# A change to a kernel

A Trainium2 kernel in raw Bass. Each change is traced through the code before it is run; then its result is given, and at the end why.

## The inputs

The reference program's inputs, by name, type and shape:

~~~text
x: float32 [6250, 256]
src: int32 [200000]
dst: int32 [200000]
edge_attr_128: float32 [200000, 128]
L0_gnn_W_edge: float32 [128, 256]
L0_gnn_b_edge: float32 [256]
L0_gnn_W1: float32 [256, 256]
L0_gnn_b1: float32 [256]
L0_gnn_W2: float32 [256, 256]
L0_gnn_b2: float32 [256]
L0_gnn_eps: float32 []
L0_gnn_gamma: float32 [256]
L0_gnn_beta: float32 [256]
L1_gnn_W: float32 [4, 256, 64]
L1_gnn_att: float32 [4, 128]
~~~

## The kernel

This version passes the check below. Parts that the changes do not touch are left out, as marked.

~~~python
from contextlib import ExitStack
import concourse.bass as bass
from concourse import mybir
ALU = mybir.AluOpType
ACT = mybir.ActivationFunctionType
AX = mybir.AxisListType
F32 = mybir.dt.float32
BF16 = mybir.dt.bfloat16
I32 = mybir.dt.int32
P = 128
NODES = 6250
EDGES = 200000
D = 256
HALF = D // P
EDGE_D = 128
HEADS = 4
HEAD_D = D // HEADS
J = 8
GROUP = P * J
GROUPS = -(-EDGES // GROUP)
EPAD = GROUPS * GROUP
RING = 4
ROUNDS = GROUPS // RING
PAIRS = J // 2
WIN = 128
ROW = D + HEADS
CHUNK = 448
CHUNKS = -(-NODES // CHUNK)
NPAD = CHUNK * CHUNKS
TAIL = NODES - CHUNK * (CHUNKS - 1)
TILES = 4
SUB = CHUNK // TILES
STEPS = CHUNKS // 2
ACC_W = NPAD + WIN
LINE = EPAD // P
BN_EPS = 1e-5
LN_EPS = 1e-5
SLOPE = 0.01
NEG = -1000.0
FAR = -1e30
TINY = 1e-37
FLOOR = -80.0
ES_LIMIT = 19.0
NEG_NEAR = -40.0
PARTS = 3
LAG = 3
WEIGHT_LOADS = 6
def build(nc, t):
    with ExitStack() as ctx:
        def sb(name, shape, dt=F32):
            return ctx.enter_context(nc.sbuf_tensor(name, shape, dt))
        def sem(name):
            return ctx.enter_context(nc.semaphore(name))
        def dram(name, shape, dt=F32):
            return nc.dram_tensor(name, shape, dt).ap()
# ... lines 56 to 64 left out
        edge_room = sb("edge_room", [P, ACC_W])
        edge_in = edge_room[:, 0:RING * GROUP].rearrange("p (r n) -> p r n", r=RING)
        den = edge_room[0:HEADS, :]
        onehot = sb("onehot", [P, 3, J, WIN])
# ... lines 69 to 83 left out
        part_i = sb("part_i", [P, 1], I32)
        part = sb("part", [P, 1])
        ones_row = sb("ones_row", [1, P])
        plan = sb("plan", [1, 3, GROUPS], I32)
# ... lines 88 to 134 left out
        def halves(ap):
            return ap.rearrange("p (k n) -> p k n", k=HALF)
        def carve(room):
            used = [0]
            def take(*shape):
                size = 1
                for n in shape:
                    size *= n
                ap = room[:, used[0]:used[0] + size]
                used[0] += size
                names = "abc"[:len(shape)]
                sizes = dict(zip(names, shape))
                return ap.rearrange(f"p ({' '.join(names)}) -> p {' '.join(names)}", **sizes) if len(shape) > 1 else ap
            return take
# ... lines 149 to 168 left out
        def acc_line(n):
            return flat[:, n * LINE * HEADS:(n + 1) * LINE * HEADS]
        def line_dst(n):
            return spare[:, n * LINE:(n + 1) * LINE].bitcast(I32)
# ... lines 173 to 179 left out
        def score_rows(n):
            return spare[:, n * J * HEADS:(n + 1) * J * HEADS]
        psum = ctx.enter_context(nc.psum_tensor("psum", [P, 8, 512], F32))
# ... lines 183 to 190 left out
        dst_in = sem("dst_in")
        passed = sem("passed")
        consts = sem("consts")
        acc_zeroed = sem("acc_zeroed")
        planned = sem("planned")
        class Layer:
            def __init__(self, n):
                s = lambda name: sem(f"{name}{n}")
                self.idx_in = [s(f"idx_in_{u}_") for u in range(RING)]
                self.rows_in = [s(f"rows_in_{u}_") for u in range(RING)]
                self.edge_in = [s(f"edge_in_{u}_") for u in range(RING)]
                self.edge_done, self.summed, self.msg_ready = s("edge_done"), s("summed"), s("msg_ready")
                self.onehot_ready, self.agg_ready, self.agg_copied = s("onehot"), s("agg"), s("aggc")
# ... lines 204 to 209 left out
                self.dst_in = [s(f"dst_in_{u}_") for u in range(2)] if n else []
        layer0, layer1 = Layer(0), Layer(1)
        half_done, added, bias_ready = sem("half_done"), sem("added"), sem("bias_ready")
        a_sum = sem("a_sum")
        def two(name):
            return [sem(f"{name}{b}_") for b in range(2)]
# ... lines 216 to 238 left out
        def rounds(eng, body, finish_nodes=None, ends=0, begun=False, peeled=0):
            def until(lo, hi):
                with eng.Fori(lo, hi) as n:
                    for u in range(RING):
                        body(n + 1, u, (n + 1) * RING + u)
            def end(n):
                return eng.value_load(node_ends[0:1, ends, bass.ds(n, 1)], min_val=0, max_val=ROUNDS - 1)
            if not begun:
                for u in range(RING):
                    body(0, u, u)
            if finish_nodes is None:
                until(0, ROUNDS - 1 - peeled)
                for n in range(ROUNDS - peeled, ROUNDS):
                    for u in range(RING):
                        body(n, u, n * RING + u)
                return
            chunks = eng.value_load(node_ends[0:1, ends, CHUNKS + 1:CHUNKS + 2], min_val=0, max_val=CHUNKS - 1)
            with eng.If(chunks > 0):
                with eng.Fori(0, chunks) as c:
                    lo, hi = end(c), end(c + 1)
                    with eng.If(hi > lo):
                        until(lo, hi)
                    finish_nodes(c, hi * RING + RING - 1)
            lo = end(chunks)
            with eng.If(lo < ROUNDS - 1):
                until(lo, ROUNDS - 1)
            return chunks
        def last_nodes(eng, finish_nodes, c0):
            with eng.If(c0 < CHUNKS - 1):
                with eng.Fori(c0, CHUNKS - 1) as c:
                    finish_nodes(c, GROUPS)
            finish_nodes(CHUNKS - 1, GROUPS)
        def filled(g):
            return -(-(EDGES - (GROUPS - 1) * GROUP) // J) if isinstance(g, int) and g == GROUPS - 1 else P
        def last_outputs(eng, first_part, rest, last, c0):
            with eng.If(c0 < CHUNKS - 1):
                with eng.Fori(c0, CHUNKS - 1) as c:
                    rest(c)
                    first_part(c + 1)
            last(CHUNKS - 1)
        def first_round(i):
            return isinstance(i, int) and i == 0
        def pass_loads(sp, L, layer, fast=False):
            again = int(layer == 1 and not fast)
            def load_ends(i, u, g):
                of_padding = isinstance(g, int) and g == GROUPS
                base = 0 if of_padding else sp.value_load(plan[0:1, 0, bass.ds(g, 1)], min_val=0, max_val=NODES)
                if not (first_round(i) and g < 2):
                    sp.wait_ge(L.spread_hot, g - 1)
                    sp.sem_inc(passed, 1)
                sp.dma_start(dst_t[:, u % 2, :], t["dst_jp"][g].to_broadcast([P, GROUP])).then_inc(L.dst_in[u % 2], 16)
                if not first_round(i):
                    sp.wait_ge(L.edge_done, g - RING + 1)
                sp.sem_inc(passed, 1)
                sp.dma_start(ed_win[:, u, :], ed_parts[bass.ds(base, WIN), :]).then_inc(L.ed_in[u], 16)
            def load_nodes(c, done):
                sp.wait_ge(a_pe1, HALF * c)
                sp.sem_inc(passed, 1)
                sp.dma_start(x_in[0], t["x_t"][:, :, bass.ds(c * CHUNK, CHUNK)]).then_inc(a_in, 16)
            def body(i, u, g):
                if layer == 0 and first_round(i):
                    return
                if not first_round(i):
                    sp.wait_ge(L.rows_in[u], 16 * J * (i + again))
                if not (fast and first_round(i)):
                    sp.dma_start(idx[:, u, :], t["src_idx"][g]).then_inc(L.idx_in[u], 16)
                if layer == 0:
                    sp.wait_ge(L.edge_done, PAIRS * (g - RING + 1))
                    sp.dma_start(edge_in[:, u, :], t["edge_t"][g]).then_inc(L.edge_in[u], 16)
                elif fast:
                    load_ends(i, u, g)
                else:
                    if not first_round(i):
                        sp.wait_ge(L.group_done, g - RING + 1)
                    sp.dma_start(expo[:, u, :], expo_tab[g]).then_inc(L.edge_in[u], 16)
            rounds(sp, body)
            if layer == 0:
# ... lines 316 to 323 left out
        def gather(L, table, width, u, count=P):
            for j in range(J):
                nc.gpsimd.indirect_dma_start(
                    rows[0:count, u, j, 0:width], None, table,
                    bass.IndirectOffsetOnAxis(ap=idx[0:count, u, j:j + 1], axis=0)).then_inc(L.rows_in[u], 16)
        def pass_gathers(pool, L, layer, begun=False):
            table, width = (t["x"], D) if layer == 0 else (z_tab, ROW)
            again = int(layer == 1 and not begun)
            def body(i, u, g):
                if not first_round(i):
                    pool.wait_ge(L.group_done, g - RING + 1)
                    pool.sem_inc(passed, 1)
                pool.wait_ge(L.idx_in[u], 16 * (i + again) + 16)
                if not first_round(i):
                    pool.sem_inc(passed, 1)
                gather(L, table, width, u, filled(g))
            rounds(pool, body, begun=begun, peeled=1)
        def turn(pe, L, dst_sem):
            pe.sem_inc(passed, 1)
            for k in range(HALF):
                last = pe.transpose(turn_ps[:, k * WIN:(k + 1) * WIN], agg_sb[:, k * P:(k + 1) * P],
                                    ident[:, :])
            if L is layer1:
                last = pe.transpose(turn_ps[0:HEADS, HALF * WIN:(HALF + 1) * WIN], agg_sb[:, D:ROW],
                                    ident[:, :])
            last.then_inc(dst_sem, 1)
# ... lines 350 to 373 left out
            def finish_nodes(c, done):
                act.wait_ge(const_in, 16 * WEIGHT_LOADS)
                for k in range(HALF):
                    act.wait_ge(a_pe1, 2 * c + k + 1)
                    act.activation(x_in[1][:, k, :], banks[bank1 + k][:, 0:CHUNK], ACT.Relu,
                                   bias=cols[:, 0, k:k + 1]).then_inc(a_act1, 1)
                act.wait_ge(a_pe2, c + 1)
                for k in range(HALF):
                    ins = act.activation(node_x[:, k, bass.ds(c * CHUNK, CHUNK)], banks[bank2 + k][:, 0:CHUNK],
                                         ACT.Identity, bias=cols[:, 1, k:k + 1])
                ins.then_inc(a_act2, 1)
            return finish_nodes
        def mlp_dve(dve, variant):
            prev = dve.alloc_register(f"prev_chunk{variant}")
            def statistics(c, n):
                for k in range(HALF):
                    dve.bn_stats(stats[:, k, bass.ds(c, 1), :].rearrange("p a s -> p (a s)"),
                                 node_x[:, k, bass.ds(c * CHUNK, n)])
            def finish_nodes(c, done):
                if isinstance(c, int):
                    dve.wait_ge(a_act2, c)
                    statistics(c - 1, CHUNK)
                    dve.wait_ge(a_act2, c + 1)
                    statistics(c, TAIL)
                else:
                    with dve.If(c > 0):
                        dve.wait_ge(a_act2, c)
                        dve.sem_inc(passed, 1)
                        dve.reg_mov(prev, c - 1)
                        statistics(dve.snap(prev, min_val=0, max_val=CHUNKS - 2), CHUNK)
            return finish_nodes
        def finish_nodes_pe(pe):
            def turn_tiles(x, out):
                for s in range(TILES):
                    for k in range(HALF):
                        last = pe.transpose(psum[0:SUB, out + s // 2, (s % 2) * D + k * P:(s % 2) * D + (k + 1) * P],
                                            x[:, k, s * SUB:(s + 1) * SUB], ident[:, :])
                    if out == 2 and s % 2 == 1:
                        last.then_inc(f_turn, 1)
                if out == 6:
                    last.then_inc(f_xt, 1)
            def turn_dens(x):
                pe.sem_inc(passed, 1)
                for s in range(TILES):
                    last = pe.transpose(turn_ps[0:SUB, s * HEADS:(s + 1) * HEADS], x[:, s * SUB:(s + 1) * SUB],
                                        ident[0:HEADS, 0:HEADS])
                last.then_inc(f_den, 1)
            def x_part(c):
                pe.wait_ge(f_copied, 3 * c + 1)
                pe.wait_ge(f_mv, c)
                turn_tiles(x_c, 6)
            def rest(c):
                pe.wait_ge(f_copied, 3 * c + 2)
                turn_dens(den_c)
                pe.wait_ge(f_copied, 3 * c + 3)
                turn_tiles(sums_c, 2)
                pe.wait_ge(f_read, c + 1)
            def last(c):
                pe.wait_ge(layer1.group_done, GROUPS)
                at = slice(c * CHUNK, (c + 1) * CHUNK)
                turn_dens(den[:, at])
                turn_tiles(acc[:, :, at], 2)
            return x_part, rest, last
        def finish_nodes_act(act, group_done):
            def x_part(c):
                act.wait_ge(f_turn, 2 * c)
                act.copy(x_c, node_x[:, :, bass.ds(c * CHUNK, CHUNK)]).then_inc(f_copied, 1)
            def deviation(c):
                act.activation(table_in[:, 0:1], ln_eps[:, :], ACT.Sqrt)
                act.wait_ge(f_mv, c + 1)
                act.activation(fin_s[0:SUB, :], fin_mv[0:SUB, :, 1], ACT.Sqrt, bias=ln_eps[0:SUB, :]).then_inc(f_std, 1)
                act.wait_ge(f_r, c + 1)
            def scale(tiles):
                for s in tiles:
                    ins = act.activation(out_c[0:SUB, s, :], out_c[0:SUB, s, :], ACT.Identity,
                                         bias=fin_m[0:SUB, s:s + 1], scale=fin_r[0:SUB, s:s + 1])
                ins.then_inc(f_nrm, 1)
            def store(c, tiles):
                act.wait_ge(f_nrm, c + 1)
                act.sem_inc(passed, 1)
                act.dma_start(t["out"][bass.ds(c * CHUNK, tiles * SUB), :].rearrange("(s p) c -> p s c", s=tiles),
                              out_c[0:SUB, 0:tiles, :]).then_inc(f_out, 16)
            def rest(c, done=GROUPS):
                at = bass.ds(c * CHUNK, CHUNK)
                act.wait_ge(group_done, done)
                act.copy(den_c, den[:, at]).then_inc(f_copied, 1)
                act.copy(sums_c, acc[:, :, at]).then_inc(f_copied, 1)
                deviation(c)
                scale(range(TILES))
                act.activation(table_in[:, 1:2], ln_eps[:, :], ACT.Exp)
                store(c, TILES)
            def last(c):
                deviation(c)
                scale(range(2))
                store(c, 2)
            return x_part, rest, last
        def finish_nodes_dve(dve):
            def x_part(c):
                at = c if isinstance(c, int) else bass.ds(c, 1)
                here = ln_mv[0:SUB, c, :, :] if isinstance(c, int) else ln_mv[0:SUB, at, :, :].rearrange(
                    "p c s q -> p (c s) q")
                dve.tensor_copy(fin_ln[0:SUB], here)
                dve.drain()
                dve.wait_ge(f_xt, c + 1)
                for s in range(TILES):
                    x = psum[0:SUB, 6 + s // 2, (s % 2) * D:(s % 2 + 1) * D]
                    dve.tensor_scalar(x, x, fin_ln[0:SUB, s, 0:1], fin_ln[0:SUB, s, 1:2], ALU.subtract, ALU.mult)
# ... lines 481 to 513 left out
            def last(c):
                normalise(c)
                for s in range(2, TILES):
                    dve.tensor_scalar(out_c[0:SUB, s, :], out_c[0:SUB, s, :], fin_r[0:SUB, s:s + 1],
                                      fin_m[0:SUB, s:s + 1], ALU.mult, ALU.add)
                dve.drain().then_inc(f_half, 1)
            return x_part, normalise, last
        def pass_matmuls(pe, L, layer, fast=False):
            if layer == 1:
                x_part, rest, last_part = finish_nodes_pe(pe)
                def finish_nodes(c, done):
                    x_part(c)
                    rest(c)
            else:
                finish_nodes = mlp_pe(pe, L.group_done)
            width = D if layer == 0 else ROW
            msgs = PAIRS if layer == 0 else 2
            def edge_products(i, u, g, pairs):
                for q in pairs:
                    if q == 0:
                        pe.wait_ge(L.edge_in[u], 16 * i + 16)
                    if not (first_round(i) and g == 0):
                        pe.wait_ge(L.summed, PAIRS * (g - 1) + q + 1)
                    for h in range(2):
                        j = 2 * q + h
                        out = banks[q][:, h * D:(h + 1) * D]
                        last = pe.matmul(out, edge_in[:, u, j * P:(j + 1) * P], w_edge[:, :], start=True, stop=True)
                    last.then_inc(L.edge_done, 1)
            def spread_ed(i, u, g):
                pe.wait_ge(L.spread_hot, g + 1)
                pe.wait_ge(L.ed_in[u % RING], 16 * (i + u // RING) + 16)
                for j in range(J):
                    last = pe.matmul(banks[0][:, j * PARTS * HEADS:(j + 1) * PARTS * HEADS],
                                     hot_t[:, j * P:(j + 1) * P], ed_win[:, u % RING, :], start=True, stop=True)
                last.then_inc(L.edge_done, 1)
            def sum_window(hot, u, dst_sem):
                for j in range(J):
                    last = pe.matmul(agg_ps[0:WIN, 0:width], onehot[:, hot, j, :], rows[:, u, j, 0:width],
                                     start=(j == 0), stop=(j == J - 1))
                last.then_inc(dst_sem, 1)
# ... lines 554 to 567 left out
            def sum_first(u, g):
                pe.wait_ge(L.onehot_ready, g + 1)
                pe.wait_ge(L.msg_ready, msgs * (g + 1))
                sum_window(u % 2, u, L.agg_ready)
            def turn_first(g, at_start):
                pe.wait_ge(L.agg_copied, g + 1)
                if not at_start:
                    pe.wait_ge(L.group_done, g)
                turn(pe, L, L.turned)
            def extras(u, g):
                windows = pe.value_load(plan[0:1, 1, bass.ds(g, 1)], min_val=1, max_val=CHUNKS * 8)
                before = pe.value_load(plan[0:1, 2, bass.ds(g, 1)], min_val=0, max_val=1 << 20)
                with pe.If(windows > 1):
                    with pe.Fori(1, windows) as k:
                        pe.wait_ge(L.x_onehot, before + k)
                        sum_window(2, u, L.x_agg)
                        pe.wait_ge(L.x_copied, before + k)
                        turn(pe, L, L.x_turned)
            def body(i, u, g):
                n = g if first_round(i) else RING
                if layer == 0:
                    edge_products(i, u, g, range(PAIRS - 1))
                if n >= 2 and not fast:
                    extras((u - 2) % RING, g - 2)
# ... lines 592 to 598 left out
                if layer == 0:
                    edge_products(i, u, g, range(PAIRS - 1, PAIRS))
                if n >= 1:
                    turn_first(g - 1, n == 1)
# ... lines 603 to 619 left out
        def pass_act(act, L, layer, fast=False):
            width = D if layer == 0 else ROW
            def copy_window(dst_sem):
                act.copy(agg_sb[:, 0:width], agg_ps[0:WIN, 0:width]).then_inc(dst_sem, 1)
            def copy_first(g, at_start):
                act.wait_ge(L.agg_ready, g + 1)
                if not at_start:
                    act.wait_ge(L.group_done, g)
                copy_window(L.agg_copied)
            def extras(g):
                windows = act.value_load(plan[0:1, 1, bass.ds(g, 1)], min_val=1, max_val=CHUNKS * 8)
                before = act.value_load(plan[0:1, 2, bass.ds(g, 1)], min_val=0, max_val=1 << 20)
                with act.If(windows > 1):
                    with act.Fori(1, windows) as k:
                        act.wait_ge(L.x_agg, before + k)
                        copy_window(L.x_copied)
            def body(i, u, g):
                start = first_round(i) and g == 0
                if layer == 0:
                    for q in range(PAIRS):
                        if q == 1 and not start:
                            copy_first(g - 1, first_round(i) and g == 1)
                        act.wait_ge(L.summed, PAIRS * g + q + 1)
                        pair = rows[:, u, 2 * q:2 * q + 2, 0:D]
                        act.activation(pair, pair, ACT.Relu).then_inc(L.msg_ready, 1)
                else:
                    if fast:
                        act.wait_ge(L.scored, g + 1)
                    else:
                        act.wait_ge(L.edge_in[u], 16 * i + 16)
                        act.wait_ge(L.rows_in[u], 16 * J * (i + 2))
                    ins = act.activation(rows[:, u, :, D:ROW], expo[:, u, :].rearrange("p (j h) -> p j h", j=J),
                                         ACT.Exp)
# ... lines 653 to 655 left out
                    if not start and not fast:
                        copy_first(g - 1, first_round(i) and g == 1)
                if not start and not fast:
                    extras(g - 1)
            if layer == 1:
                x_part, rest, last_part = finish_nodes_act(act, L.group_done)
                def finish_nodes(c, done):
                    x_part(c)
                    rest(c, done)
# ... lines 665 to 676 left out
        def pass_vector(dve, L, layer, fast=False):
            window_base = dve.alloc_register(f"window_base{layer}{fast}")
            def score_edges(i, u, g):
# ... lines 680 to 683 left out
                dve.drain()
                dve.wait_ge(L.rows_in[u], 16 * J * (i + 1))
                dve.tensor_tensor(js(score[:, 0, :]), js(score[:, 2, :]), rows[:, u, :, D:ROW], ALU.add)
                dve.tensor_scalar(score[:, 1, :], score[:, 2, :], es_top[:, 0:1], None, ALU.add)
# ... lines 688 to 694 left out
            def add_window(base):
                at = bass.ds(base, WIN)
                last = dve.tensor_tensor(acc[:, :, at], acc[:, :, at],
                                         turn_ps[:, 0:HALF * WIN].rearrange("p (k n) -> p k n", k=HALF), ALU.add)
                if layer == 1:
                    last = dve.tensor_tensor(den[:, at], den[:, at],
                                             turn_ps[0:HEADS, HALF * WIN:(HALF + 1) * WIN], ALU.add)
                return last
            def add_turned(base):
                at = bass.ds(base, WIN)
                dve.tensor_tensor(acc[:, :, at], acc[:, :, at], psum[:, 4:6, 0:WIN], ALU.add)
                dve.tensor_tensor(den[:, at], den[:, at], banks[2][0:HEADS, 0:WIN], ALU.add)
            def make_hot_t(i, u, g):
                dve.wait_ge(L.dst_in[u % 2], 32 * i + 16 * (u // 2) + 16)
                if not (isinstance(g, int) and g == 0):
                    dve.wait_ge(L.edge_done, g)
                for q in range(4):
                    part = slice(q * GROUP // 4, (q + 1) * GROUP // 4)
                    last = dve.tensor_scalar(hot_t[:, part], dst_t[:, u % 2, part], node_at[:, bass.ds(g, 1)], None,
                                             ALU.is_equal)
                last.then_inc(L.spread_hot, 1)
# ... lines 716 to 737 left out
            def offsets(g):
                return dst_off[:, bass.ds(g, 1), :].rearrange("p g j -> p (g j)")
            def make_onehot(hot, off, dst_sem):
                dve.tensor_tensor(onehot[:, hot, :, :], off.unsqueeze(2).to_broadcast([P, J, WIN]),
                                  iota[:, :].unsqueeze(1).to_broadcast([P, J, WIN]), ALU.is_equal).then_inc(dst_sem, 1)
            def make_onehot_psum(hot, off):
                dve.tensor_tensor(onehot[:, hot, :, :], off.unsqueeze(2).to_broadcast([P, J, WIN]),
                                  iota_ps.unsqueeze(1).to_broadcast([P, J, WIN]),
                                  ALU.is_equal).then_inc(L.onehot_ready, 1)
            def body(i, u, g):
                if fast:
                    make_onehot_psum(u % 2, offsets(g))
                else:
                    make_onehot(u % 2, offsets(g), L.onehot_ready)
                if layer == 0:
                    dve.wait_ge(L.rows_in[u], 16 * J * (i + 1))
                    def add_bias(q):
                        pair = rows[:, u, 2 * q:2 * q + 2, 0:D]
                        dve.tensor_tensor(pair, pair, b_edge[:, :].unsqueeze(1).to_broadcast([P, 2, D]), ALU.add)
                    def add_edges(q):
                        dve.wait_ge(L.edge_done, PAIRS * g + q + 1)
                        pair = rows[:, u, 2 * q:2 * q + 2, 0:D]
                        dve.tensor_tensor(pair, pair, banks[q][:, :].rearrange("p (j d) -> p j d", j=2),
                                          ALU.add).then_inc(L.summed, 1)
                    add_bias(0)
                    add_bias(1)
                    dve.drain()
                    add_edges(0)
                    add_bias(2)
                    add_edges(1)
                    add_bias(3)
                    dve.drain()
                    add_edges(2)
                    add_edges(3)
                else:
                    if fast:
                        score_edges(i, u, g)
                    dve.wait_ge(L.summed, g + 1)
                    for q in range(2):
                        js = slice(q * J // 2, (q + 1) * J // 2)
                        z = rows[:, u, js, 0:D].rearrange("p j (h f) -> p j h f", h=HEADS)
                        w = rows[:, u, js, D:ROW]
                        if fast:
                            w = expo_ps[:, q * J * HEADS // 2:(q + 1) * J * HEADS // 2].rearrange(
                                "p (j h) -> p j h", h=HEADS)
                        dve.tensor_tensor(z, z, w.unsqueeze(3).to_broadcast([P, J // 2, HEADS, HEAD_D]),
                                          ALU.mult).then_inc(L.msg_ready, 1)
                if fast and layer == 1:
                    make_hot_t(i, u + 1, g + 1)
                if not (first_round(i) and g == 0):
                    finish((u - 1) % RING, g - 1)
            if fast and layer == 1:
                make_hot_t(0, 0, 0)
            if layer == 1:
                x_part, normalise, last_part = finish_nodes_dve(dve)
                def finish_nodes(c, done):
                    x_part(c)
                    normalise(c)
            else:
                finish_nodes = mlp_dve(dve, int(fast))
            c0 = rounds(dve, body, finish_nodes if fast else None, ends=1)
            if layer == 1:
                x_part(c0 if fast else 0)
            finish(RING - 1, GROUPS - 1)
            if layer == 1:
                last_outputs(dve, x_part, normalise, last_part, c0 if fast else 0)
            else:
                last_nodes(dve, finish_nodes, 0)
        def single0_loads(sp):
            def load_nodes(c, at):
                sp.wait_ge(a_sum, c)
                sp.sem_inc(passed, 1)
                sp.dma_start(x_in[0], t["x_t"][:, :, bass.ds(c * CHUNK, CHUNK)]).then_inc(a_in, 16)
            def body(i, u, g):
                if first_round(i):
                    return
                sp.wait_ge(layer0.rows_in[u], 16 * J * i)
                sp.dma_start(idx[:, u, :], t["src_idx"][g]).then_inc(layer0.idx_in[u], 16)
                sp.wait_ge(half_done, 2 * (g - RING) + 2)
                sp.dma_start(edge_in[:, u, :], t["edge_t"][g]).then_inc(layer0.edge_in[u], 16)
            c0 = rounds(sp, body, load_nodes)
            last_nodes(sp, load_nodes, c0)
        def single0_gathers(pool):
            def body(i, u, g):
                pool.wait_ge(half_done, 2 * (g - RING) + 5)
                pool.sem_inc(passed, 1)
                pool.wait_ge(layer0.idx_in[u], 16 * i + 16)
                pool.sem_inc(passed, 1)
                gather(layer0, t["x"], D, u, filled(g))
            rounds(pool, body, begun=True, peeled=1)
        def single0_matmuls(pe):
            def edge_products(i, u, g, b):
                if b == 0:
                    pe.wait_ge(layer0.edge_in[u], 16 * i + 16)
                if not (first_round(i) and g == 0):
                    pe.wait_ge(added, 2 * g + b - 1)
                for q in range(2):
                    bank = banks[2 * b + q]
                    pe.matmul(bank[:, 0:2 * D], ones_bf[:, :], bias_rhs[:, :], start=True, stop=False)
                    for h in range(2):
                        j = 4 * b + 2 * q + h
                        last = pe.matmul(bank[:, h * D:(h + 1) * D], edge_in[:, u, j * P:(j + 1) * P], w_edge[:, :],
                                         start=False, stop=(h == 1))
                return last
            def sum_half(u, g, b, early):
                if b == 0:
                    pe.wait_ge(layer0.onehot_ready, g + 1)
                    if not early:
                        pe.wait_ge(layer0.agg_copied, g - 1)
                pe.wait_ge(layer0.msg_ready, 2 * g + b + 1)
                for j in range(4 * b, 4 * b + 4):
                    last = pe.matmul(banks[4 + u % 2][:, 0:D], onehot[:, u % 2, j, :], rows[:, u, j, 0:D],
                                     start=(j == 0), stop=(j == J - 1))
                return last
            def turn_window(u, g, early):
                pe.wait_ge(layer0.agg_copied, g + 1)
                if not early:
                    pe.wait_ge(layer0.group_done, g - 1)
                for k in range(HALF):
                    last = pe.transpose(banks[6 + u % 2][:, k * WIN:(k + 1) * WIN], agg_sb[:, k * P:(k + 1) * P],
                                        ident[:, :])
                return last
            def body(i, u, g):
                n = g if first_round(i) else GROUPS
                if n >= 3:
                    turn_window((u - 3) % RING, g - 3, n < 5)
                if n >= 2:
                    sum_half((u - 2) % RING, g - 2, 1, n < 4)
                edge_products(i, u, g, 0).then_inc(half_done, 1)
                if n >= 1:
                    sum_half((u - 1) % RING, g - 1, 0, n < 3)
                edge_products(i, u, g, 1).then_inc(half_done, 1)
            def first_product(c):
                pe.wait_ge(a_sum, c + 1)
                for m in range(HALF):
                    for k in range(HALF):
                        last = pe.matmul(banks[2 + m][:, 0:CHUNK], w1[:, k, m * P:(m + 1) * P],
                                         acc[:, k, bass.ds(c * CHUNK, CHUNK)], start=(k == 0), stop=(k == HALF - 1))
                    last.then_inc(a_pe1, 1)
            def second_product(c):
                pe.wait_ge(a_act1, 2 * c + 2)
                for m in range(HALF):
                    for k in range(HALF):
                        last = pe.matmul(banks[m][:, 0:CHUNK], w2[:, k, m * P:(m + 1) * P], x_in[1][:, k, :],
                                         start=(k == 0), stop=(k == HALF - 1))
                    last.then_inc(a_pe2, 1)
            def finish_nodes(c, at):
                pe.wait_ge(added, 2 * at + 1)
                with pe.If(c > 0):
                    second_product(c - 1)
                pe.wait_ge(added, 2 * at + 2)
                first_product(c)
                pe.wait_ge(a_act2, c + 1)
                pe.wait_ge(a_act1, 2 * c + 2)
            def finish_last(c, at):
                first_product(c)
                pe.wait_ge(a_act2, c + 1)
                second_product(c)
            pe.wait_ge(bias_ready, 1)
            pe.wait_ge(const_in, 16 * WEIGHT_LOADS)
            c0 = rounds(pe, body, finish_nodes)
            u = lambda g: g % RING
            turn_window(u(GROUPS - 3), GROUPS - 3, False)
            sum_half(u(GROUPS - 2), GROUPS - 2, 1, False).then_inc(half_done, 1)
            sum_half(u(GROUPS - 1), GROUPS - 1, 0, False).then_inc(half_done, 1)
            turn_window(u(GROUPS - 2), GROUPS - 2, False).then_inc(half_done, 1)
            sum_half(u(GROUPS - 1), GROUPS - 1, 1, False).then_inc(half_done, 1)
            turn_window(u(GROUPS - 1), GROUPS - 1, False).then_inc(half_done, 1)
            pe.wait_ge(added, 2 * GROUPS)
            with pe.If(c0 > 0):
                second_product(c0 - 1)
            last_nodes(pe, finish_last, c0)
        def single0_act(act):
            def relu(u, g, b):
                act.wait_ge(added, 2 * g + b + 1)
                half = rows[:, u, 4 * b:4 * b + 4, 0:D]
                act.activation(half, half, ACT.Relu).then_inc(layer0.msg_ready, 1)
            def copy_window(u, g, halves):
                act.wait_ge(half_done, halves)
                act.copy(agg_sb[:, 0:D], banks[4 + u % 2][:, 0:D]).then_inc(layer0.agg_copied, 1)
            def body(i, u, g):
                relu(u, g, 0)
                if not (first_round(i) and g < 2):
                    copy_window((u - 2) % RING, g - 2, 2 * g + 1)
                relu(u, g, 1)
            def first_relu(c):
                for k in range(HALF):
                    act.wait_ge(a_pe1, 2 * c + k + 1)
                    act.activation(x_in[1][:, k, :], banks[2 + k][:, 0:CHUNK], ACT.Relu,
                                   bias=cols[:, 0, k:k + 1]).then_inc(a_act1, 1)
            before = act.alloc_register("chunk_before")
            def second_bias(c):
                for k in range(HALF):
                    act.wait_ge(a_pe2, 2 * c + k + 2)
                    ins = act.activation(node_x[:, k, bass.ds(c * CHUNK, CHUNK)], banks[k][:, 0:CHUNK],
                                         ACT.Identity, bias=cols[:, 1, k:k + 1])
                ins.then_inc(a_act2, 1)
            def finish_nodes(c, at):
                with act.If(c > 0):
                    act.reg_mov(before, c - 1)
                    second_bias(act.snap(before, min_val=0, max_val=CHUNKS - 2))
                first_relu(c)
            def finish_last(c, at):
                first_relu(c)
                second_bias(c)
            act.wait_ge(const_in, 16 * WEIGHT_LOADS)
            act.sem_inc(a_act2, 1)
            act.sem_inc(a_pe2, 1)
            c0 = rounds(act, body, finish_nodes)
            copy_window((GROUPS - 2) % RING, GROUPS - 2, 2 * GROUPS + 1)
# ... lines 948 to 952 left out
        def single0_vector(dve):
            def step():
                dve.drain()
            def add_edges(i, u, g, b):
                dve.wait_ge(half_done, 2 * g + b + 1)
                half = rows[:, u, 4 * b:4 * b + 4, 0:D]
                dve.tensor_tensor(half, half, psum[:, 2 * b:2 * b + 2, :].rearrange("p b (j d) -> p (b j) d", j=2),
                                  ALU.add).then_inc(added, 1)
            def make_onehot(u, g):
                n = J
                here = dst_off[:, bass.ds(g, 1), 0:n].rearrange("p g j -> p (g j)")
                dve.tensor_tensor(onehot[:, u % 2, 0:n, :], here.unsqueeze(2).to_broadcast([P, n, WIN]),
                                  iota_turn[(u + 1) % 2].unsqueeze(1).to_broadcast([P, n, WIN]),
                                  ALU.is_equal).then_inc(layer0.onehot_ready, 1)
            def add_window(u, g, halves):
                base = dve.value_load(plan[0:1, 0, bass.ds(g, 1)], min_val=0, max_val=NODES)
                at = bass.ds(base, WIN)
                dve.wait_ge(half_done, halves)
                dve.tensor_tensor(acc[:, :, at], acc[:, :, at],
                                  banks[6 + u % 2][:, 0:HALF * WIN].rearrange("p (k n) -> p k n", k=HALF), ALU.add)
                dve.drain().then_inc(layer0.group_done, 1)
            def body(i, u, g):
                dve.wait_ge(layer0.rows_in[u], 16 * J * (i + 1))
                add_edges(i, u, g, 0)
                make_onehot(u, g)
                if not (first_round(i) and g < 3):
                    add_window((u - 3) % RING, g - 3, 2 * g + 1)
                add_edges(i, u, g, 1)
            prev = dve.alloc_register("prev_chunk_single")
            def add_nodes(c):
                chunk = acc[:, :, bass.ds(c * CHUNK, CHUNK)]
                dve.wait_ge(a_in, 16 * c + 16)
                dve.scalar_tensor_tensor(chunk, x_in[0], eps1[:, 0:1], chunk, ALU.mult, ALU.add).then_inc(a_sum, 1)
            def statistics(c, n):
                for k in range(HALF):
                    dve.bn_stats(stats[:, k, bass.ds(c, 1), :].rearrange("p a s -> p (a s)"),
                                 node_x[:, k, bass.ds(c * CHUNK, n)])
            def earlier_statistics(c, back):
                with dve.If(c > back - 1):
                    dve.wait_ge(a_act2, c + 2 - back)
                    dve.sem_inc(passed, 1)
                    dve.reg_mov(prev, c - back)
                    statistics(dve.snap(prev, min_val=0, max_val=CHUNKS - 2), CHUNK)
            def finish_nodes(c, at):
                add_nodes(c)
                earlier_statistics(c, 2)
            def finish_last(c, at):
                add_nodes(c)
                if isinstance(c, int):
                    dve.wait_ge(a_act2, c + 1)
                    statistics(c - 1, CHUNK)
                else:
                    earlier_statistics(c, 1)
# ... lines 1006 to 1016 left out
        def nodes(c):
            return slice(c * CHUNK, (c + 1) * CHUNK)
        @block.sync
        def _(sp):
            for u in range(RING):
                sp.dma_start(idx[:, u, :], t["src_idx"][u]).then_inc(layer0.idx_in[u], 16)
            for out, of in ((wz[:, :, 0:D], t["wz"]), (att[:, 0, :], t["att_src"].to_broadcast([P, D])),
                            (att[:, 1, :], t["att_dst"].to_broadcast([P, D]))):
# ... lines 1025 to 1032 left out
            for u in range(RING):
                sp.dma_start(edge_in[:, u, :], t["edge_t"][u]).then_inc(layer0.edge_in[u], 16)
            for out, of in ((cols[:, 0, :], t["b1"]), (cols[:, 1, :], t["b2"]),
                            (cols[:, 2, :], t["gamma"]), (cols[:, 3, :], t["beta"]),
# ... lines 1037 to 1040 left out
            with sp.If(one_window < 1):
                pass_loads(sp, layer0, 0)
            with sp.Else():
                single0_loads(sp)
# ... lines 1045 to 1047 left out
            def load_x(c):
                if c >= 4:
                    sp.wait_ge(l_res, c - 3)
                sp.sem_inc(passed, 1)
                sp.dma_start(buf_x[c % 4], t["x_t"][:, :, nodes(c)]).then_inc(l_in[c % 4], 16)
            def table_rows(tab, c):
                return tab[nodes(c), :].rearrange("(s p) c -> p s c", s=TILES)
            for c in range(4):
                load_x(c)
            for u in range(RING):
                sp.wait_ge(layer0.rows_in[u], 16 * J * ROUNDS)
                sp.dma_start(idx[:, u, :], t["src_idx"][u]).then_inc(layer1.idx_in[u], 16)
            for c in range(CHUNKS):
                if c + 4 < CHUNKS:
                    load_x(c + 4)
                sp.wait_ge(l_zc, TILES * (c + 1))
                sp.sem_inc(passed, 1)
                sp.dma_start(table_rows(z_tab, c), z_sb[c % 2][0:SUB, :, 0:ROW]).then_inc(l_zout[c % 2], 16)
                sp.wait_ge(l_split, c + 1)
                sp.sem_inc(passed, 1)
                sp.dma_start(table_rows(ed_parts, c),
                             ed_split[0:SUB, c * TILES:(c + 1) * TILES].rearrange("p s q h -> p s (q h)")).then_inc(
# ... lines 1070 to 1076 left out
            with sp.If(bounded < 1):
                for u in range(RING):
                    sp.wait_ge(layer1.rows_in[u], 16 * J)
                for tab, lo in ((es_tab, 0), (ed_tab, HEADS)):
                    sp.dma_start(tab.rearrange("(s p) c -> p s c", p=SUB),
# ... lines 1082 to 1107 left out
        def _(pool):
# ... lines 1109 to 1115 left out
            for u in range(RING):
                pool.wait_ge(layer0.idx_in[u], 16)
                gather(layer0, t["x"], D, u)
            pool.wait_ge(ends_ready, 1)
            one_window = pool.value_load(single[0:1, 0:1], min_val=0, max_val=1)
            with pool.If(one_window < 1):
                pass_gathers(pool, layer0, 0, begun=True)
            with pool.Else():
                single0_gathers(pool)
            pool.wait_ge(a_pe1, HALF * CHUNKS)
            pool.sem_inc(passed, 1)
            nc.gpsimd.memset(acc[:, :, :], 0.0)
            for c in range(CHUNKS):
                at = slice(c * TILES, (c + 1) * TILES)
                pool.wait_ge(l_zc, TILES * (c + 1))
                pool.sem_inc(passed, 1)
                nc.gpsimd.tensor_copy(score_all[0:SUB, at, :], z_sb[c % 2][0:SUB, :, D:D + 2 * HEADS])
                pool.drain().then_inc(l_es, 1)
                rest = [score_all[0:SUB, at, HEADS:], ed_rest[0:SUB, 0], ed_rest[0:SUB, 1]]
                for q in range(PARTS):
# ... lines 1136 to 1138 left out
                    if q < PARTS - 1:
                        nc.gpsimd.tensor_tensor(rest[q + 1], rest[q], part_q, ALU.subtract)
                        pool.drain()
                pool.sem_inc(l_split, 1)
            pool.drain().then_inc(layer1.acc_zero, 1)
            for b in range(2):
# ... lines 1145 to 1150 left out
            with pool.If(bounded < 1):
                with pool.Fori(0, GROUPS // 2) as i:
                    for u in range(2):
                        g = i * 2 + u
                        pool.wait_ge(s_idx[u], 32 * i + 32)
                        pool.sem_inc(passed, 1)
                        for j in range(J):
                            for n, tab in ((u, es_tab), (2 + u, ed_tab)):
# ... lines 1159 to 1169 left out
        def _(pe):
# ... lines 1171 to 1180 left out
            with pe.If(one_window < 1):
                pass_matmuls(pe, layer0, 0)
                pe.wait_ge(a_act2, CHUNKS)
            with pe.Else():
                single0_matmuls(pe)
                pe.wait_ge(a_act2, CHUNKS + 1)
            def turn_nodes(c):
                pe.wait_ge(l_res, c + 1)
                if c >= 2:
                    pe.wait_ge(l_stat, c - 1)
                for s in range(TILES):
                    at = slice(c * CHUNK + s * SUB, c * CHUNK + (s + 1) * SUB)
                    for k in range(HALF):
                        last = pe.transpose(psum[0:SUB, 6 * (c % 2) + s // 2, (s % 2) * D + k * P:(s % 2) * D + (k + 1) * P],
                                            node_x[:, k, at], ident[:, :])
                last.then_inc(l_turn, 1)
            def project(c):
                for s in range(TILES):
                    at = slice(c * CHUNK + s * SUB, c * CHUNK + (s + 1) * SUB)
                    if c >= 1:
                        pe.wait_ge(l_zc, TILES * (c - 1) + s + 1)
                    for k in range(HALF):
                        last = pe.matmul(psum[0:SUB, 2 + s, 0:D + 2 * HEADS], node_x[:, k, at], wz[:, k, :],
                                         start=(k == 0), stop=(k == 1))
                    last.then_inc(l_z, 1)
# ... lines 1206 to 1230 left out
        def _(act):
# ... lines 1232 to 1235 left out
            with act.If(one_window < 1):
                pass_act(act, layer0, 0)
            with act.Else():
                single0_act(act)
# ... lines 1240 to 1242 left out
            def batch_norm(c):
                if c >= 2:
                    act.wait_ge(l_res, c - 1)
                for k in range(HALF):
                    ins = act.activation(buf_r[c % 2][:, k, :], node_x[:, k, nodes(c)], ACT.Relu,
                                         bias=bn_shift[:, k:k + 1], scale=bn_scale[:, k:k + 1])
                ins.then_inc(l_bn, 1)
            def deviation(c):
                act.wait_ge(l_stat, c + 1)
                act.activation(ln_std[0:SUB, c % 2, :], ln_mv[0:SUB, c, :, 1], ACT.Sqrt,
                               bias=ln_eps[0:SUB, :]).then_inc(l_std, 1)
            def scale_rows(c):
                act.wait_ge(l_rstd, c + 1)
                if c >= 2:
                    act.wait_ge(l_es, c - 1)
                    act.wait_ge(l_zout[c % 2], 16 * (c // 2))
                for s in range(TILES):
                    act.wait_ge(l_z, TILES * c + s + 1)
                    act.activation(z_sb[c % 2][0:SUB, s, :], psum[0:SUB, 2 + s, 0:D + 2 * HEADS], ACT.Copy,
                                   scale=ln_rstd[0:SUB, c % 2, s:s + 1]).then_inc(l_zc, 1)
# ... lines 1263 to 1280 left out
        def _(dve):
            def step(ins=None):
                dve.drain()
            dve.wait_ge(consts, 2)
            dve.tensor_copy(part[:, :], part_i[:, :])
            dve.memset(zero_f[:, :], 0.0)
            dve.drain().then_inc(zero_ready, 1)
# ... lines 1288 to 1327 left out
            dve.memset(node_at[:, GROUPS:], 0.0)
            dve.tensor_scalar(node_at[:, 0:GROUPS], first_f[:, :], part[:, 0:1], None, ALU.add)
            dve.tensor_tensor(plan[:, 1, :], firsts[0:1, 1, :], firsts[0:1, 0, :], ALU.subtract)
            step()
# ... lines 1332 to 1339 left out
            dve.tensor_tensor(plan[:, 2, :], plan_f[:, 2, :], plan_f[:, 0, :], ALU.subtract)
            dve.tensor_scalar(counts[:, :], part[:, :], float(CHUNK), float(CHUNK), ALU.mult, ALU.add)
            step()
            dve.tensor_scalar(is_before, first_f[:, :], counts[:, 0:1], None, ALU.is_lt)
# ... lines 1344 to 1371 left out
            dve.wait_ge(const_in, 16 * WEIGHT_LOADS)
            dve.sem_inc(passed, 1)
            step()
            dve.tensor_scalar(w1x[:, :, :], w1, eps1[:, 0:1], None, ALU.mult).then_inc(w1x_ready, 1)
            one_window = dve.value_load(single[0:1, 0:1], min_val=0, max_val=1)
            with dve.If(one_window < 1):
                pass_vector(dve, layer0, 0)
            with dve.Else():
                single0_vector(dve)
# ... lines 1381 to 1393 left out
            def residual(c):
                dve.wait_ge(l_in[c % 4], 16 * (c // 4) + 16)
                dve.wait_ge(l_bn, c + 1)
                dve.tensor_tensor(node_x[:, :, nodes(c)], buf_x[c % 4], buf_r[c % 2], ALU.add).then_inc(l_res, 1)
            def statistics(c):
                dve.wait_ge(l_turn, c + 1)
                for s in range(TILES):
                    dve.bn_stats(fin_stats[0:SUB, s, :], psum[0:SUB, 6 * (c % 2) + s // 2, (s % 2) * D:(s % 2 + 1) * D])
                step()
                for s in range(TILES):
                    dve.bn_aggr(ln_mv[0:SUB, c, s, :], fin_stats[0:SUB, s, :])
                dve.drain().then_inc(l_stat, 1)
            def deviation(c):
                dve.wait_ge(l_std, c + 1)
                if c >= 2:
                    dve.wait_ge(l_zc, TILES * (c - 1))
                dve.reciprocal(ln_rstd[0:SUB, c % 2, :], ln_std[0:SUB, c % 2, :])
                dve.drain().then_inc(l_rstd, 1)
                dve.tensor_copy(ln_mv[0:SUB, c, :, 1], ln_rstd[0:SUB, c % 2, :])
# ... lines 1413 to 1441 left out
            with dve.If(bounded < 1):
# ... lines 1443 to 1467 left out
                for n in range(2):
                    pen, data, way = ((pen_in, e, slice(None)), (pen_out, f, slice(None, None, -1)))[n]
                    end = (LINE - 1, 0)[n]
                    for h in range(HEADS):
# ... lines 1472 to 1513 left out
def kernel(x, src, dst, edge_attr_128, L0_gnn_W_edge, L0_gnn_b_edge, L0_gnn_W1, L0_gnn_b1, L0_gnn_W2, L0_gnn_b2,
# ... lines 1515 to 1529 left out
    arrays = {
# ... lines 1531 to 1538 left out
        "last": dst_p[GROUP - 1::GROUP].reshape(1, GROUPS),
        "edge_t": edge_p.reshape(GROUPS, P, J, EDGE_D).transpose(0, 3, 2, 1).reshape(GROUPS, EDGE_D, GROUP),
        "x_t": by_half(x_t),
        "w_edge": np.asarray(L0_gnn_W_edge),
# ... lines 1543 to 1552 left out
    for name, a in arrays.items():
        a = np.ascontiguousarray(a)
        feeds[f"in_{name}"] = a
        t[name] = nc.dram_tensor(f"in_{name}", a.shape, mybir.dt.from_np(a.dtype), kind="ExternalInput").ap()
    t["out"] = nc.dram_tensor("out_0", (NODES, D), F32, kind="ExternalOutput").ap()
# ... lines 1558 to 1561 left out
~~~

## The check

Each version is built for the chip and then run in the instruction-level simulator with its race detector on. The run must end, and the outputs must be finite and agree with the reference within bounds. A version can fail by a data race, a semaphore race, a deadlock, NaN or inf, wrong values, a read of memory that it has not written, or a refusal by the build. The simulator fills memory that was never written with NaN and refuses most reads of bytes that still belong to an earlier tile.

## Change 1, to the kernel above

~~~diff
--- before.py
+++ after.py
@@ -814,7 +814,15 @@
                 sp.wait_ge(layer0.rows_in[u], 16 * J * i)
                 sp.dma_start(idx[:, u, :], t["src_idx"][g]).then_inc(layer0.idx_in[u], 16)
                 sp.wait_ge(half_done, 2 * (g - RING) + 2)
-                sp.dma_start(edge_in[:, u, :], t["edge_t"][g]).then_inc(layer0.edge_in[u], 16)
+                for q in range(PAIRS):
+                    if q % 2 == 1:
+                        sp.wait_ge(added, 2 * (g - RING) + 2 + q)
+                        sp.sem_inc(passed, 1)
+                    elif q == 2:
+                        sp.wait_ge(half_done, 2 * (g - RING) + 4)
+                        sp.sem_inc(passed, 1)
+                    part = slice(2 * q * P, 2 * (q + 1) * P)
+                    sp.dma_start(edge_in[:, u, part], t["edge_t"][g, :, part]).then_inc(layer0.edge_in[u], 16)
             c0 = rounds(sp, body, load_nodes)
             last_nodes(sp, load_nodes, c0)
         def single0_gathers(pool):
@@ -828,7 +836,7 @@
         def single0_matmuls(pe):
             def edge_products(i, u, g, b):
                 if b == 0:
-                    pe.wait_ge(layer0.edge_in[u], 16 * i + 16)
+                    pe.wait_ge(layer0.edge_in[u], 16 * PAIRS * i + 16)
                 if not (first_round(i) and g == 0):
                     pe.wait_ge(added, 2 * g + b - 1)
                 for q in range(2):
~~~

### Trace

1. The diff, hunk by hunk.
   - Hunk 1, `single0_loads.body`: one load of `edge_in[:, u, :]` (1024 columns) becomes four of 256 columns, each adding 16 to `layer0.edge_in[u]`. New waits are on `added` (q=1, 3) and `half_done` (q=2), with `passed` increments. A local name `part` appears.
   - Hunk 2, `single0_matmuls.edge_products`: the wait on `layer0.edge_in[u]` goes from `16 * i + 16` to `16 * PAIRS * i + 16`.

2. Does the new wait value match the increments? Round 0 is loaded by the sync block, `for u in range(RING): sp.dma_start(edge_in[:, u, :], ...)`, one DMA of 16 per slot; `body` returns on `first_round(i)`.
   - Rounds 1 to 48 add 4 x 16 = 64 each. After round i the total is 16 + 64i: 16 at i=0, 80 at i=1, 1616 at i=25, 3088 at i=48.
   - The wait gives 64i + 16, the same numbers, and `PAIRS` is 8 // 2 = 4.

3. Can a partial total meet the wait through a later round's increments? The Trainium skill's DMA page warns that two DMAs in flight sharing a semaphore can fill a count early. Here the wait for round i asks for the whole sum of all four loads. The next round's loads into slot u come behind `sp.wait_ge(half_done, 2 * (g - RING) + 2)`, which follows the matmuls that passed this wait. No fifth DMA can be in flight, so 64i + 16 means that all four landed.

4. Are the overwritten bytes free? Parts cover columns 256q to 256q+255, that is j = 2q and 2q+1; the four tile 0..1023 exactly. PE reads j = 4b..4b+3.
   - `edge_products(i, u, g, 1).then_inc(half_done, 1)` brings half_done to 2g+2, so the wait 2(g-4)+2 says that both halves of group g-4 were read.
   - Matmuls complete in program order by the skill's tensor page, and the increment sits on the last matmul. That wait stands before q=0 and covers q=1..3 as well. For g=4: half_done >= 2, group 0 fully read.

5. Do the added waits close a cycle? `added` reaches 2k+b+1 after `add_edges` of group k, half b.
   - For q=1 the value 2(g-4)+3 is (g-3, half 0). For q=2, half_done 2(g-4)+4 is the second product of g-3. For q=3, 2(g-4)+5 is (g-2, half 0).
   - g=4: added >= 3 (group 1), half_done >= 4, added >= 5 (group 2). All three concern round 0, whose edge data, indices and gathers come before the branch.
   - g=100: group 98 half 0 needs the product 98 on PE and rows of 98. PE reaches body 98 before body 100. `idx` of 98 was issued in SP body 98, earlier on the queue, and the gather wait is half_done 2(98-4)+5 = 193, which is group 96's first product.
   - g=195: group 193, likewise earlier. Each dependency points to a lower group.

6. Does the in-between DVE and PE work depend on load g? DVE before (g-2, 0) does `add_edges` of g-3 and `add_window` with half_done 2(g-3)+1, all from PE body g-3. PE body g-2 needs `added` 2(g-2)-1, and `sum_half` needs ACT's relu of earlier groups. No term names group g; the cycle is absent.

7. What about node chunks, where engines leave the group loop? PE's `finish_nodes(c, at)` follows body `at`. SP's `load_nodes(c, at)` follows SP body `at`, which now asks for `added` of (at-2, 0). DVE produces that before its own `finish_nodes`, where `add_nodes` waits for `a_in`. So SP reaches the `x_in` load without help from the chunk work. The DVE call to `rounds` is left out (`single0_vector` is partly hidden), so this rests on the printed `at` of PE and SP.

8. The other branch: `pass_loads` still adds 16 per round and `pass_matmuls` still waits `16 * i + 16`. They run only under `one_window < 1`, so the two counts never mix. Layer 1 has its own semaphores. A hidden wait on layer 0's `edge_in` cannot be excluded, yet none is printed.

9. Legality and names. `t["edge_t"][g, :, part]` has shape [128, 256] from an array (GROUPS, EDGE_D, GROUP), matching `edge_in[:, u, part]`; rows are contiguous 256-element runs over 128 partitions. `part` is local to `body`, which uses no outer `part`. `added`, `half_done` and `passed` exist before. `passed` has no printed waiter, so its extra increments meet no wait. A run-time `g` already indexes this tensor as `[g]`; the tuple form differs only in the later slice.

10. Weighing: the riskiest new access is the part-3 write into slot u, closed by half_done >= 2(g-4)+2; the matching read is closed by 64i + 16. The waits only delay loads, to lower groups' progress. What remains is the builder's handling of the tuple index and registers. The forecast is a pass.

Verdict before the run: it passes the check (chance of passing: 88 in 100).

### Result

The version passed the check. It also gave the right result on a Trainium2 chip.

## Why change 1 passed

A near version failed with a semaphore race:

~~~text
SemaphoreRace: SP (I-268) waits for semaphore $115 rows_in_1_0 >= 32, which can be met by Pool (I-1274) (incremented it to 16), Pool (I-1277) (incremented it to 32) and also by Pool (I-1292) (incremented it to 112), Pool (I-1295) (incremented it to 128): on hardware the wait may pass after either.
~~~

From that version to this one:

~~~diff
--- before.py
+++ after.py
@@ -815,8 +815,11 @@
                 sp.dma_start(idx[:, u, :], t["src_idx"][g]).then_inc(layer0.idx_in[u], 16)
                 sp.wait_ge(half_done, 2 * (g - RING) + 2)
-                ahead = (u + 1) % RING
                 for q in range(PAIRS):
-                    sp.wait_ge(layer0.rows_in[ahead], 16 * (J * (i if ahead else i + 1) - J + 2 * q + 2))
-                    sp.sem_inc(passed, 1)
+                    if q % 2 == 1:
+                        sp.wait_ge(added, 2 * (g - RING) + 2 + q)
+                        sp.sem_inc(passed, 1)
+                    elif q == 2:
+                        sp.wait_ge(half_done, 2 * (g - RING) + 4)
+                        sp.sem_inc(passed, 1)
                     part = slice(2 * q * P, 2 * (q + 1) * P)
                     sp.dma_start(edge_in[:, u, part], t["edge_t"][g, :, part]).then_inc(layer0.edge_in[u], 16)
@@ -833,9 +836,6 @@
         def single0_matmuls(pe):
             def edge_products(i, u, g, b):
-                if first_round(i):
-                    if b == 0:
-                        pe.wait_ge(layer0.edge_in[u], 16)
-                else:
-                    pe.wait_ge(layer0.edge_in[u], 16 * (PAIRS * i - PAIRS + 2 * b + 3))
+                if b == 0:
+                    pe.wait_ge(layer0.edge_in[u], 16 * PAIRS * i + 16)
                 if not (first_round(i) and g == 0):
                     pe.wait_ge(added, 2 * g + b - 1)
~~~

The change could most easily have broken where one DMA semaphore now counts four loads. Each adds 16 to `layer0.edge_in[u]`, they may be in flight together, and the skill's DMA page says an intermediate value does not tell which bytes have landed. The PE line `pe.wait_ge(layer0.edge_in[u], 16 * PAIRS * i + 16)` asks for all of them: 16 from round 0 and 64 for each later round, so 80 in round 1. The next loads into the slot come only behind `sp.wait_ge(half_done, 2 * (g - RING) + 2)`, so no later round can fill the count.

The added pacing waits are on `added` and `half_done`, raised by DVE and PE instructions, not by DMAs.

The near version paced its loads by `layer0.rows_in[ahead]`. For u=0, i=1, q=0 its wait is 16 * (8 - 8 + 2) = 32, on `rows_in_1_0`. Eight gathers of round 0 raise that semaphore to 128; the message shows 32 could be met by the first two or by the last ones. That is the deciding rule, from the message and the skill page alike. The near PE wait at i=1, b=0 was 16 * 3 = 48, two of four loads beyond round 0: likely the same fault, but the message does not name it and it was not run alone.

The trace in hindsight. The forecast was right. Step 3 decided it: the PE wait asks for the whole sum, and the next round's loads are held back by `half_done`; steps 2 and 4 recount correctly. Step 7 is false in "without help from the chunk work": `load_nodes` has `sp.wait_ge(a_sum, c)`, and `a_sum` is raised by DVE's `add_nodes` of the earlier chunks, so for c >= 1 the load does depend on chunk work. That work is an earlier chunk's, so no cycle follows. Step 7 also rested on DVE's left-out `rounds` call, and step 10 left the tuple index to the builder; the pass settles both for this build. Step 8's unseen waits on `edge_in` caused no failure in this run.

To carry over. When one load is split into several DMAs on one semaphore, or loads are paced by a semaphore that several gathers raise, check that each increment a wait does not count, the next round's included, is ordered after that wait or after the increments that the wait counts.
